# A change to a kernel

A Trainium2 kernel in Tile. Each change is traced through the code before it is run; then its result is given, and at the end why.

## The inputs

From the reference program:

~~~python
kernel_name = 'mk_cond_seq_d2_seqx_r4_a9ae1b'
~~~

The reference program's inputs, by name, type and shape:

~~~text
x: float32 [4, 512, 512]
itok_B_17_1546: int32 [4]
itok_B_1_2: int32 [4]
_lenS: int32 [4]
L0_cond_Wq: float32 [512, 512]
L0_cond_Wk: float32 [512, 512]
L0_cond_Wv: float32 [512, 512]
L0_cond_Wp: float32 [512, 512]
L0_cond_bp: float32 [512]
L0_cond_cW1: float32 [512, 2048]
L0_cond_cb1: float32 [2048]
L0_cond_cW2: float32 [2048, 512]
L0_cond_cb2: float32 [512]
L0_cond_mW1: float32 [1024, 2048]
L0_cond_mb1: float32 [2048]
L0_cond_mW2: float32 [2048, 512]
L0_cond_mb2: float32 [512]
L1_cond_W_down: float32 [3, 512, 256]
L1_cond_b_down: float32 [3, 256]
L1_cond_W_up: float32 [3, 256, 512]
L1_cond_b_up: float32 [3, 512]
L1_cond_ln_w: float32 [3, 512]
L1_cond_ln_b: float32 [3, 512]
~~~

## The kernel

This version passes the check below. Parts that the changes do not touch are left out, as marked.

~~~python
from contextlib import ExitStack
import concourse.bass as bass
import concourse.tile as tile
from concourse import mybir
from concourse.masks import make_identity
from concourse._compat import with_exitstack
F32 = mybir.dt.float32
I32 = mybir.dt.int32
AF = mybir.ActivationFunctionType
ALU = mybir.AluOpType
AX = mybir.AxisListType
PSUM = bass.MemoryType.PSUM
DRAM = bass.MemoryType.DRAM
@with_exitstack
def kernel_body(
    ctx: ExitStack,
    tc: tile.TileContext,
    x: bass.AP,
    codes: bass.AP,
    stream: bass.AP,
    Wq: bass.AP,
    Wk: bass.AP,
    Wv: bass.AP,
    Wp: bass.AP,
    bp: bass.AP,
# ... lines 26 to 40 left out
):
    nc = tc.nc
    B, T, V = x.shape
    HID = cW1.shape[1]
    E, _, BN = W_down.shape
    P = 128
    NT = T // P
    NV = V // P
    NH = HID // P
    NB = BN // P
    HH = HID // 2
    SCALE = float(V) ** -0.5
    EPS = 1e-5
    FIRST_C = (2, 1, 5, 6, 7, 3, 4)
    FIRST = (1, 5, 6, 7, 2, 3, 4)
    SECOND = (3, 1, 5, 6, 7, 2, 4)
    const = ctx.enter_context(tc.tile_pool(name="const", bufs=1))
    small = ctx.enter_context(tc.tile_pool(name="small", bufs=4))
    spill = ctx.enter_context(tc.tile_pool(name="spill", bufs=1, space=DRAM))
    psum = ctx.enter_context(tc.tile_pool(name="psum", bufs=8, space=PSUM))
    def bank(name):
        return psum.tile([P, 512], F32, tag="bank", name=name)
    hidden = [const.tile([P, 8, 512], F32, name=f"hidden{i}") for i in range(4)]
    big = [hidden[i // 2][:, 4 * (i % 2) : 4 * (i % 2) + 4, :] for i in range(8)]
    cms = [const.tile([P, 4, 512], F32, name=f"cms{i}") for i in range(2)]
    mod = [const.tile([P, 4, 512], F32, name=f"mod{i}") for i in range(2)]
    wide = const.tile([P, 8, 512], F32, name="wide")
    slot = [wide[:, 4 * i : 4 * i + 4, :].rearrange("p c n -> p (c n)") for i in range(2)]
    slot += [const.tile([P, 2048], F32, name=f"slot{i}") for i in range(2, 8)]
    wslot = [const.tile([P, 2048], F32, name=f"wslot{i}") for i in range(4)]
    part = const.tile([P, 4, 512], F32, name="part")
    first = const.tile([P, 2, 512], F32, name="first")
    evacs = [0]
    def evacuate(dst, src):
        evacs[0] += 1
        if evacs[0] % 2:
            i = nc.vector.tensor_copy(dst, src)
            if evacs[0] < 20:
                tc.keep_in_program_order(i)
        else:
            nc.scalar.copy(dst, src)
    def weight(engines, src, dst):
        w = dst.rearrange("p (c n) -> p c n", c=4)
        n = 4 // len(engines)
        rows = src.rearrange("(h c p) n -> h p c n", c=n, p=P)
        for i, eng in enumerate(engines):
            eng.dma_start(out=w[:, n * i : n * (i + 1), :], in_=rows[i])
        return w
    def quarters(src, dst, eng):
        w = dst.rearrange("p (c n) -> p c n", c=4)
        for r, k in QUARTERS:
            rows, columns = slice(256 * r, 256 * r + 256), slice(256 * k, 256 * k + 256)
            eng.dma_start(
                out=w[:, 2 * r : 2 * r + 2, columns],
                in_=src[rows, columns].rearrange("(c p) n -> p c n", p=P),
            )
        return w
    QUARTERS = ((0, 0), (0, 1), (1, 0), (1, 1))
    wq = quarters(Wq, slot[0], nc.sync)
    wk = quarters(Wk, slot[1], nc.scalar)
    ident = const.tile([P, P], F32, name="ident")
    make_identity(nc, ident)
    def load_x(b, eng, dst):
        eng.dma_start(out=dst, in_=x[b].rearrange("(t p) v -> p t v", p=P))
        return dst
    def rows_of(t):
        return t.rearrange("p (c n) -> p c n", c=4)
    def load_squares(src, dst, eng):
        squares = src.rearrange("(i r) (d a c) -> a r d i c", r=32, a=4, c=32)
        for a in range(4):
            tc.keep_in_program_order(eng.dma_start(
                out=dst[32 * a : 32 * a + 32].rearrange("p d (i c) -> p d i c", c=32),
                in_=squares[a],
            ))
        return dst
    x_places = (big[0], big[1], rows_of(slot[6]), rows_of(slot[7]))
    x_rows = [load_x(b, nc.sync, x_places[b]) for b in range(2)]
    wp = weight((nc.sync, nc.sync), Wp, slot[3])
    wv = load_squares(Wv, rows_of(slot[2]), nc.sync)
    x_squares = []
    bias_src = (bp, cb1, cb2, mb1, mb2)
    counts = [v.shape[0] // P for v in bias_src]
    nbias = sum(counts)
    bias_rows = const.tile([nbias, P], F32, name="bias_rows")
    at = 0
    for v, n in zip(bias_src, counts):
        nc.gpsimd.dma_start(
            out=bias_rows[at : at + n, :], in_=v.rearrange("(c p) -> c p", p=P)
        )
        at += n
    bias = const.tile([P, nbias], F32, name="bias")
    def load_bias():
        bias_ps = bank("bias_ps")
        nc.tensor.transpose(bias_ps[:, :nbias], bias_rows, ident[:nbias, :nbias])
        nc.vector.tensor_copy(bias, bias_ps[:, :nbias])
    starts = [sum(counts[:i]) for i in range(len(counts))]
    bp_c, cb1_c, cb2_c, mb1_c, mb2_c = (
        bias[:, s : s + n] for s, n in zip(starts, counts)
    )
    pos_i = const.tile([P, NV], I32, name="pos_i")
    nc.gpsimd.iota(pos_i, pattern=[[P, NV]], base=0, channel_multiplier=1)
    code_i = const.tile([P, B], I32, name="code_i")
    nc.gpsimd.dma_start(out=code_i, in_=codes.partition_broadcast(P))
    str_i = const.tile([P, B], I32, name="str_i")
    nc.gpsimd.dma_start(out=str_i, in_=stream.partition_broadcast(P))
    eps = const.tile([P, 1], F32, name="eps")
    nc.vector.memset(eps, EPS)
    touched = const.tile([P, 1], F32, name="touched")
    nc.scalar.copy(touched, eps)
    zeros = const.tile([P, P], F32, name="zeros")
    nc.vector.memset(zeros, 0.0)
    idle_ps = bank("idle_ps")
    for _ in range(8):
        nc.tensor.matmul(idle_ps[:, :P], lhsT=zeros, rhs=zeros, start=True, stop=True)
    def weight_sums(a11, a12, a21, a22, s1, s2, s3, s4, eng=None):
        eng = eng or nc.gpsimd
        eng.tensor_tensor(s1, a21, a22, ALU.add)
        eng.tensor_tensor(s2, s1, a11, ALU.subtract)
        eng.tensor_tensor(s3, a11, a21, ALU.subtract)
        eng.tensor_tensor(s4, a12, s2, ALU.subtract)
    def token_sums(b11, b12, b21, b22, t1, t2, t3, t4, eng=None, pinned=False):
        eng = eng or nc.vector
        for out_, one, two in ((t1, b12, b11), (t2, b22, t1), (t3, b22, b12), (t4, b21, t2)):
            i = eng.tensor_tensor(out_, one, two, ALU.subtract)
            if pinned:
                tc.keep_in_program_order(i)
    def flat(t):
        return t.rearrange("p c n -> p (c n)")
# ... lines 169 to 172 left out
    c1_outer = [spill.tile([P, 3, 2, 2, 256], F32, name=f"c1_outer{u}") for u in range(2)]
    c1_inner = {
        (p, u): spill.tile([P, n], F32, name=f"c1_inner_{p}_{u}")
# ... lines 176 to 178 left out
    def load_c1(u):
        for m in range(2):
            raw = slot[4 + m].rearrange("p (c h n) -> p c h n", c=4, h=2)
            for h in range(2):
                at = h * HH + m * 512 + u * 256
                nc.gpsimd.dma_start(
                    out=raw[:, :, h, :],
                    in_=cW1[:, at : at + 256].rearrange("(c p) n -> p c n", p=P),
                )
    def expand_c1(u, then):
        raw = [t.rearrange("p (c h n) -> p c h n", c=4, h=2) for t in slot[4:6]]
        to = slot[1][:, 1024:].rearrange("p (k n) -> p k n", k=4)
        inner_sums = [to[:, k] for k in range(4)]
        weight_sums(
            raw[0][:, 0, 0, :], raw[0][:, 1, 0, :], raw[1][:, 0, 0, :], raw[1][:, 1, 0, :], *inner_sums
        )
        nc.gpsimd.dma_start(out=c1_inner[1, u], in_=slot[1][:, 1024:])
        yield
        spaces = (slot[1][:, :1024], flat(part)[:, :1024], flat(part)[:, 1024:], flat(first))
        sums = [t.rearrange("p (m c n) -> p m c n", m=2, c=2) for t in spaces]
        for m in range(2):
# ... lines 200 to 206 left out
        nc.gpsimd.dma_start(out=outer[:, 2048:], in_=flat(first))
        yield
        s1 = sums[0]
        weight_sums(s1[:, 0, 0, :], s1[:, 0, 1, :], s1[:, 1, 0, :], s1[:, 1, 1, :], *inner_sums)
        nc.gpsimd.dma_start(out=c1_inner[5, u], in_=slot[1])
        yield
    def c1_plain(p, g, m):
        k, o = C1_PLAIN[p]
        at = o * HH + m * 512 + g * 256
        return cW1[k * 256 : (k + 1) * 256, at : at + 256].rearrange("(c p) n -> p c n", p=P)
    def expand_c1_late(raws, sums):
        units = [(p, u) for p in C1_KEPT for u in range(2)]
        def block_of(i):
            return raws[i % 4].rearrange("p (m c n) -> p m c n", m=2, c=2)
        def load(i):
            p, u = units[i]
            raw = block_of(i)
            if p in C1_SUM:
                nc.gpsimd.dma_start(out=raw, in_=c1_outer[u][:, C1_SUM[p]])
            else:
                for m in range(2):
                    nc.gpsimd.dma_start(out=raw[:, m], in_=c1_plain(p, u, m))
        def begin():
            for i in range(min(4, len(units))):
                load(i)
        def rest():
            for i, (p, u) in enumerate(units):
                raw = block_of(i)
                to = sums[i % 4].rearrange("p (k n) -> p k n", k=4)
                weight_sums(
                    raw[:, 0, 0], raw[:, 0, 1], raw[:, 1, 0], raw[:, 1, 1],
                    *(to[:, k] for k in range(4)),
                )
                if i + 4 < len(units):
                    load(i + 4)
                nc.gpsimd.dma_start(out=c1_inner[p, u], in_=sums[i % 4])
                yield
        return begin, rest()
    PLAIN = {1: (0, 0), 2: (1, 0), 4: (1, 1)}
    def kept(name, units):
        return {
            (p, u): spill.tile([P, 1024 if p in PLAIN else 2048], F32, name=f"{name}_{p}_{u}")
            for p in range(1, 8)
            for u in range(units)
        }
# ... lines 252 to 254 left out
    def block(t):
        return t.rearrange("p (c n) -> p c n", c=4)
    def sums_of(t):
        return t.rearrange("p (k c n) -> p k c n", k=4, c=2)
    def inner_sums(a, to):
        s = sums_of(to)
        weight_sums(
            a[:, 0:2, :P], a[:, 2:4, :P], a[:, 0:2, P:], a[:, 2:4, P:],
            s[:, 0], s[:, 1], s[:, 2], s[:, 3],
        )
# ... lines 265 to 277 left out
    def expand(unit, raw, pairs, last, then):
        src, is_first, dst, u = unit
# ... lines 280 to 285 left out
        def tt(out_, a, b, op):
            nc.gpsimd.tensor_tensor(out_, a, b, op)
        def keep(p, t):
            nc.gpsimd.dma_start(out=dst[p, u], in_=t)
# ... lines 290 to 292 left out
        def plain(*blocks):
            for p, a, t in blocks:
                inner_sums(a, t[:, 1024:])
                keep(p, t[:, 1024:])
                yield
        def fourth(s4, t):
            inner_sums(s4, t[:, 1024:])
            nc.gpsimd.dma_start(out=block(dst[3, u][:, :1024]), in_=s4)
            nc.gpsimd.dma_start(out=dst[3, u][:, 1024:], in_=t[:, 1024:])
            yield
        def full(*sums):
            for p, t in sums:
                inner_sums(block(t[:, :1024]), t[:, 1024:])
                keep(p, t)
                yield
        if last is not None:
            yield from plain((2, a12, one), (1, a11, three), (4, a22, two))
            tt(block(last), a12, s2, ALU.subtract)
            then()
            yield from full((5, one), (7, three), (6, two))
            yield from fourth(block(last), one)
        else:
            yield from plain((2, a12, one))
            tt(a12, a12, s2, ALU.subtract)
            yield from fourth(a12, three)
            yield from plain((1, a11, two), (4, a22, one))
            then()
            yield from full((5, one), (7, three), (6, two))
    def expand_all(units, raw, pairs, last, end=None):
        if last is None:
            load_raw(*units[0][:2], units[0][3], raw)
        for n, unit in enumerate(units):
            def then():
                if n + 1 < len(units):
                    load_raw(*units[n + 1][:2], units[n + 1][3], raw)
                elif end is not None:
                    end()
            yield from expand(unit, raw, pairs, last, then)
    m1_units = [(mW1, True, m1_kept, u) for u in range(4)]
    m2_units = [(mW2, False, m2_kept, u) for u in range(2)]
    def expansion():
        c2_units = [(cW2, False, c2_kept, u) for u in range(2)]
        load_c1(0)
        yield from expand_c1(0, lambda: load_c1(1))
        yield from expand_c1(1, lambda: load_raw(cW2, False, 0, slot[4:6]))
        constants()
        yield from expand_all(
            c2_units + m1_units, slot[4:6], (flat(part), slot[3], slot[1]), flat(first)
        )
    def late_expansion():
        spaces = (flat(mod[0]), flat(mod[1]), slot[0])
        quarters = lambda tiles: [t[:, at : at + 1024] for t in tiles for at in (0, 1024)]
        begin, rest = expand_c1_late(quarters(slot[6:8]), quarters(spaces[:2]))
        yield from expand_all(m2_units, slot[6:8], spaces, None, begin)
        yield from rest
    def inner_weights(src, is_first, store, p, u):
        w = next_weights()
        if p not in PLAIN:
            nc.sync.dma_start(out=w, in_=store[p, u])
        else:
            h, o = PLAIN[p]
            a = block(w[:, :1024])
            if is_first:
                at = o * HH + u * 256
                nc.sync.dma_start(
                    out=a,
                    in_=src[h * V : (h + 1) * V, at : at + 256].rearrange("(c p) n -> p c n", p=P),
                )
            else:
                for i in range(2):
                    at = h * HH + i * HH // 2 + u * 256
                    nc.sync.dma_start(
                        out=a[:, 2 * i : 2 * i + 2, :],
                        in_=src[at : at + 256, o * 256 : o * 256 + 256].rearrange(
                            "(c p) n -> p c n", p=P
                        ),
                    )
            nc.sync.dma_start(out=w[:, 1024:], in_=store[p, u])
        a, s = block(w[:, :1024]), sums_of(w[:, 1024:])
        return {
# ... lines 373 to 375 left out
    def steps(gen, n):
        for _ in range(n):
            next(gen, None)
    expanding = expansion()
    def transposed(get, dst, finish=None):
        begin_transposed(get, dst, finish)()
    def begin_transposed(get, dst, finish=None):
# ... lines 383 to 388 left out
        def end():
            for d in range(4):
                if finish is None:
                    evacuate(dst[:, d, :], ps[d])
                else:
                    finish(d, ps[d])
        return end
    def chunks(t):
        return lambda c: t[:, c, :]
    def into(t):
        return lambda d, ps: evacuate(t[:, d, :], ps)
    w_qk, w_vp = cms
    pos = const.tile([P, NV], F32, name="pos")
    code = const.tile([P, B], F32, name="code")
    ex = const.tile([P, B], F32, name="ex")
    wrap = const.tile([P, B], F32, name="wrap")
    ex_v = const.tile([P, B], F32, name="ex_v")
    ex_bn = const.tile([P, B], F32, name="ex_bn")
    idx_e = const.tile([P, B], I32, name="idx_e")
    idx_d = const.tile([P, B, NV], I32, name="idx_d")
    idx_u = const.tile([P, B, NB], I32, name="idx_u")
    target = const.tile([P, B, NV], F32, name="target")
# ... lines 411 to 426 left out
    def add(dst, a, b):
        nc.vector.tensor_tensor(dst, a, b, ALU.add)
    def block_operands(v0, v1, space, pinned=False):
        t12, t34 = (t.rearrange("p (k c) n -> p k c n", k=2) for t in space)
        b11, b12, b21, b22 = v0[:, 0:2, :], v1[:, 0:2, :], v0[:, 2:4, :], v1[:, 2:4, :]
        t1, t2, t3, t4 = t12[:, 0], t12[:, 1], t34[:, 0], t34[:, 1]
        token_sums(b11, b12, b21, b22, t1, t2, t3, t4, pinned=pinned)
        return {1: b11, 2: b21, 3: b22, 4: t4, 5: t1, 6: t2, 7: t3}
    def minus(out_, one, two):
        nc.vector.tensor_tensor(out_, one, two, ALU.subtract)
    def second_operand(v0, v1, space):
        t12, t34 = (t.rearrange("p (k c) n -> p k c n", k=2) for t in space)
        t1, t2, t3, t4 = t12[:, 0], t12[:, 1], t34[:, 0], t34[:, 1]
        def take(half, at, ps, beside=None):
            c, n = at
            into_ = slice(2 * half + c.start, 2 * half + c.stop)
            nc.scalar.copy(v1[:, into_, n], ps)
            if half == 0:
                minus(t1[:, c, n], ps, v0[:, into_, n])
            else:
                minus(t2[:, c, n], ps, t1[:, c, n])
                minus(t3[:, c, n], ps, v1[:, c, n])
            if beside is not None:
                beside()
            if half == 1:
# ... lines 452 to 457 left out
    temps = [0]
    def seven(rows, matmuls, keep, order, then=None, copy=nc.scalar.copy, at=None):
        w, x, y, c1, c15 = ([None] * rows for _ in range(5))
        def space():
            temps[0] += 1
            k = temps[0] % 4
            return wslot[3][:, 512 * k : 512 * k + 512] if at is None else at[:, k, :]
        for p in order:
            for r in range(rows):
# ... lines 467 to 472 left out
                if p == 1:
                    c1[r] = space()
                    copy(c1[r], ps)
                elif p == 5:
                    c15[r] = space()
# ... lines 478 to 493 left out
    def pair_product(lhs, rhs, out, bias_c=None, beside=None, then=None, at=None):
        def matmuls(p, r, ps, first_):
            for c in range(2):
                nc.tensor.matmul(
                    ps,
                    lhsT=lhs[p][:, c, r * P : (r + 1) * P],
                    rhs=rhs[p][:, c, :],
                    start=(first_ and c == 0),
                    stop=(c == 1),
                    skip_group_check=True,
                )
        def keep(r, place, ps):
            o, k = place
            dst = out[k][:, 2 * o + r, :]
            if bias_c is None:
                nc.scalar.copy(dst, ps)
            else:
                nc.scalar.activation(dst, ps, AF.Identity, bias=bias_c[:, 2 * o + r : 2 * o + r + 1])
            if beside is not None:
                beside(r, place, ps)
        seven(2, matmuls, keep, (1, 2, 5, 6, 7, 4, 3), then, at=at)
    def halves(t):
        return t[:, 0:2, :256], t[:, 2:4, :256], t[:, 0:2, 256:], t[:, 2:4, 256:]
    def left_operand(t, s):
        a11, a12, a21, a22 = halves(t)
        s1, s2, s3, s4 = (s[:, k] for k in range(4))
        return {1: a11, 2: a12, 3: s4, 4: a22, 5: s1, 6: s2, 7: s3}
    def left_sums(t, s):
        with tc.high_priority():
            weight_sums(*halves(t), *(s[:, k] for k in range(4)))
    def right_operand(t, s):
        b11, b21, b12, b22 = halves(t)
        t1, t2, t3, t4 = (s[:, k] for k in range(4))
        return {1: b11, 2: b21, 3: b22, 4: t4, 5: t1, 6: t2, 7: t3}
    def right_from_psum(t, s, copy=True):
        t1, t2, t3, t4 = (s[:, k] for k in range(4))
        def finish(d, ps):
            if copy:
                nc.scalar.copy(t[:, d, :], ps)
            c = d % 2
            if d < 2:
                minus(t1[:, c], ps[:, 256:], t[:, c, :256])
            else:
                minus(t2[:, c], ps[:, 256:], t1[:, c])
                minus(t3[:, c], ps[:, 256:], t[:, c, 256:])
                minus(t4[:, c], ps[:, :256], t2[:, c])
        return finish
    def small_product(
        lhs, rhs, keep, then=None, copy=nc.scalar.copy, order=(1, 5, 6, 2, 7, 3, 4)
    ):
        def matmuls(p, _, ps, first_):
            v = ps.rearrange("p (j n) -> p j n", j=2)
            for j in range(2):
                for c in range(2):
                    nc.tensor.matmul(
                        v[:, j, :],
                        lhsT=lhs[p][:, c, j * P : (j + 1) * P],
                        rhs=rhs[p][:, c, :],
                        start=(first_ and j == 0 and c == 0),
                        stop=(c == 1),
                        skip_group_check=True,
                    )
        seven(
            1, matmuls, lambda _, place, ps: keep(*place, ps.rearrange("p (j n) -> p j n", j=2)),
            order, then, copy,
        )
    def sums_in(t):
        return t.rearrange("p (k c n) -> p k c n", k=4, c=2)
    def right_sums(t, w):
        b11, b21, b12, b22 = halves(t)
        t3, t4, t2, t1 = halves(w)
        for out_, one, two in ((t1, b12, b11), (t2, b22, t1), (t3, b22, b12), (t4, b21, t2)):
            nc.gpsimd.tensor_tensor(out_, one, two, ALU.subtract)
        return {1: b11, 2: b21, 3: b22, 4: t4, 5: t1, 6: t2, 7: t3}
    def folded(lhs, rhs, w, s, then=None, order=(1, 2, 5, 6, 7, 3, 4)):
        s1, s2, s3, s4 = (s[:, k] for k in range(4))
        held = []
        def keep(half, columns, ps):
            if (half, columns) == (0, 0):
                held.append(ps)
                return
            if (half, columns) == (1, 1):
                nc.scalar.copy(w[:, 0:2, :256], held.pop())
            nc.scalar.copy(w[:, 2 * half : 2 * half + 2, 256 * columns : 256 * columns + 256], ps)
            if (half, columns) == (1, 1):
                held.append(ps)
            elif (half, columns) == (0, 1):
                minus(s3, w[:, 0:2, :256], ps)
                minus(s2, held[0], s3)
                add(s1, held[0], w[:, 0:2, 256:])
            elif (half, columns) == (1, 0):
                minus(s4, ps, s2)
        small_product(lhs, rhs, keep, then, order=order)
        return left_operand(w, s)
    xT_kept = [spill.tile([P, 4, 512], F32, name=f"xT_kept{b}") for b in range(B)]
    attn_kept = [spill.tile([P, 4, 512], F32, name=f"attn_kept{b}") for b in range(B)]
    def softmax(k, lhs, rhs, then):
        got = {}
        def keep(half, key_half, ps):
            got[half, key_half] = ps
            if (half, 1 - key_half) not in got:
                return
            blocks = (got[half, 0], got[half, 1])
            tops = small.tile([P, 2, 2], F32, name="tops")
            for i, blk in enumerate(blocks):
                nc.vector.tensor_reduce(tops[:, :, i], blk, AX.X, ALU.max)
            top = small.tile([P, 2], F32, name="top")
            nc.vector.tensor_reduce(top, tops, AX.X, ALU.max)
            low = small.tile([P, 2], F32, name="low")
            nc.scalar.activation(low, top, AF.Copy, scale=-SCALE)
            totals = small.tile([P, 2, 2], F32, name="totals")
            rows = mod[k][:, 2 * half : 2 * half + 2, :]
            for j in range(2):
                for i, blk in enumerate(blocks):
                    nc.scalar.activation(
                        rows[:, j, 256 * i : 256 * i + 256], blk[:, j, :], AF.Exp,
                        bias=low[:, j : j + 1], scale=SCALE, accum_out=totals[:, j, i : i + 1],
                    )
            total = small.tile([P, 2], F32, name="total")
            nc.vector.tensor_reduce(total, totals, AX.X, ALU.add)
            inv = small.tile([P, 2], F32, name="inv")
            nc.vector.reciprocal(inv, total)
            for j in range(2):
                nc.scalar.activation(
                    rows[:, j, :], rows[:, j, :], AF.Copy, scale=inv[:, j : j + 1]
                )
        small_product(lhs, rhs, keep, then, nc.vector.tensor_copy if k else nc.scalar.copy)
    def beside_u(s, u):
        held = {}
        def take(r, place, ps):
            o, k = place
            s1, s2, s3, s4 = (s[k][:, i, r] for i in range(4))
            def lower(ps):
                minus(s2, ps[:, 256:], s3)
                add(s1, ps[:, 256:], u[k][:, r, 256:])
                minus(s4, ps[:, :256], s2)
            if o == 0:
                minus(s3, ps[:, :256], u[k][:, r, 256:])
                if k == 1:
                    lower(held[r])
            elif k == 0:
                lower(ps)
            else:
                held[r] = ps
        return take
    lhs_vp = None
    next_operands = None
    def places(pair):
        return big[2 + 2 * pair : 4 + 2 * pair], (big[6:8], big[0:2])[pair]
    def first_operand(pair):
        xT, t_x = places(pair)
        return begin_transposed(
            chunks(x_rows[2 * pair]), xT[0], right_from_psum(xT[0], sums_in(flat(t_x[0])))
        )
    def both_operands(pair):
        xT, _ = places(pair)
        operands, take = second_operand(*xT, mod)
        beside = right_from_psum(xT[1], sums_in(flat(places(pair)[1][1])), copy=False)
        transposed(
            chunks(x_rows[2 * pair + 1]), xT[1],
# ... lines 654 to 660 left out
    def keep_turned(pair):
        for k in range(2):
            nc.scalar.dma_start(out=xT_kept[2 * pair + k], in_=places(pair)[0][k])
    def turn_squares(k):
        xT, t_x = places(1)
        nc.vector.transpose(xT[k], x_squares[k])
        x_rows.append(load_x(2 + k, nc.sync, x_places[2 + k]))
        b11, b21, b12, b22 = halves(xT[k])
        t = sums_in(flat(t_x[k]))
        token_sums(b11, b12, b21, b22, *(t[:, i] for i in range(4)))
    wq_t, wk_t, s_q, t_k = big[4], big[5], sums_in(wslot[0]), sums_in(wslot[1])
    lhs_q, rhs_k = left_operand(wq_t, s_q), right_operand(wk_t, t_k)
    def turned_quarter(w, r, k):
        ps = bank("tr_ps")
        for j in range(2):
            for i in range(2):
                at = 256 * j + P * i
                nc.tensor.transpose(
                    ps[:, at : at + P], w[:, 2 * r + i, (2 * k + j) * P : (2 * k + j + 1) * P], ident
                )
        return ps.rearrange("p (j n) -> p j n", j=2)
    kept_quarters = []
    def both_quarters(r, k):
        of_q, of_k = turned_quarter(wq, r, k), turned_quarter(wk, r, k)
        place = slice(2 * k, 2 * k + 2), slice(256 * r, 256 * r + 256)
        nc.scalar.copy(wq_t[:, place[0], place[1]], of_q)
        if r == 0:
            nc.vector.tensor_copy(wk_t[:, place[0], place[1]], of_k)
        else:
            nc.scalar.copy(wk_t[:, place[0], place[1]], of_k)
        s1, s2, s3, s4 = (s_q[:, i] for i in range(4))
        t1, t2, t3, t4 = (t_k[:, i] for i in range(4))
# ... lines 693 to 707 left out
    lhs_qk = folded(
        lhs_q, rhs_k, w_qk, sums_in(slot[0]),
        {
            1: [lambda r=r, k=k: both_quarters(r, k) for r, k in QUARTERS[2:]],
            6: [lambda: ends.append(first_operand(0))],
            7: [lambda: ends[0]()],
        },
    )
    load_bias()
    begun = both_operands(0)
    for pair in range(B // 2):
        s0, s1 = 2 * pair, 2 * pair + 1
        xT, t_x = places(pair)
        t_x = [sums_in(flat(t)) for t in t_x]
        u = big[4 - 2 * pair : 6 - 2 * pair]
        attn = big[6:8]
        s_u = [sums_in(wslot[k]) for k in range(2)]
        s_x = [sums_in(wslot[k]) for k in (2, 0)]
        t_p = t_x
        then = {}
        wv_t = mod[0]
        left_sums(x_rows[s0], s_x[0])
        if pair:
            s_x[1] = sums_in(flat(attn[1]))
            left_sums(x_rows[s1], s_x[1])
        if pair == 0:
            with tc.high_priority():
                rhs_wp = right_sums(wp, w_vp)
            steps(expanding, 2)
            s_v = sums_in(slot[2])
            def turn_wv():
                nc.vector.transpose(wv_t, wv)
                weight_sums(*halves(wv_t), *(s_v[:, k] for k in range(4)), nc.vector)
            then[7] = [turn_wv]
        pair_product(lhs_qk, begun, u, beside=beside_u(s_u, u), then=then)
        if pair == 0:
            lhs_vp = folded(
                left_operand(wv_t, s_v), rhs_wp, w_vp, s_v, order=(1, 5, 6, 2, 7, 3, 4)
            )
        steps(expanding, 6 if pair else 4)
        pT, mix = u, xT
        if pair == 0:
            for b in range(2, B):
                nc.scalar.copy(x_places[b][:, 0, :1], u[1][:, 3, :1])
                x_squares.append(load_squares(x[b], x_places[b], nc.sync))
        def turn(k):
            transposed(lambda t: mod[k][:, t, :], pT[k], right_from_psum(pT[k], t_p[k]))
        for k in range(2):
            softmax(
                k, left_operand(u[k], s_u[k]), right_operand(xT[k], t_x[k]),
                {7: [lambda: turn(0)]} if k else None,
            )
            if k == 0 and pair == 0:
                left_sums(x_rows[s1], s_x[1])
        for k in range(2):
            if k == 0:
                def keep(half, tokens, ps):
                    nc.scalar.copy(
                        mix[0][:, 2 * half : 2 * half + 2, 256 * tokens : 256 * tokens + 256], ps
                    )
            else:
                operands, take = second_operand(*mix, mod)
                held = []
                def keep(half, tokens, ps):
                    if (half, tokens) == (1, 1):
                        held.append(ps)
                        return
                    take(half, (slice(0, 2), slice(256 * tokens, 256 * tokens + 256)), ps)
                    if (half, tokens) == (0, 1):
                        take(1, (slice(0, 2), slice(256, 512)), held[0])
            small_product(
                left_operand(x_rows[s0 + k], s_x[k]), right_operand(pT[k], t_p[k]), keep,
                {7: [lambda: turn(1)]} if k == 0 else None,
                nc.scalar.copy if k else nc.vector.tensor_copy,
            )
            if pair == 0:
                turn_squares(k)
            steps(expanding, 6)
        then = {}
        if pair == 0:
            keep_turned(1)
# ... lines 789 to 794 left out
    def next_weights():
        turns[0] += 1
        return wslot[turns[0] % len(wslot)]
    def inner(matmuls, out, width, bias_c=None, tmp=first):
# ... lines 799 to 805 left out
        def product_of(q):
            ps = bank(f"i{q}")
            return matmuls(q, ps)
        def plus(dst, ps, other, o=None):
            if bias_c is None or o is None:
                nc.vector.tensor_tensor(dst, ps, other, ALU.add)
            else:
                nc.vector.scalar_tensor_tensor(
                    dst, ps, bias_c[:, o : o + 1], other, ALU.add, ALU.add
                )
        p1 = product_of(1)
        nc.scalar.copy(c1, p1)
        p5 = product_of(5)
        plus(z21, product_of(6), c1)
# ... lines 820 to 826 left out
    def inner_operands(t, half, sums, eng=None, pinned=False):
        b11, b12 = t[:, :half, :256], t[:, :half, 256:]
        b21, b22 = t[:, half:, :256], t[:, half:, 256:]
        t1, t2, t3, t4 = sums
        token_sums(b11, b12, b21, b22, t1, t2, t3, t4, eng, pinned)
        return {1: b11, 2: b21, 3: b22, 4: t4, 5: t1, 6: t2, 7: t3}
    def gelu(block, half, bias_c, tiles):
        for t in tiles:
            nc.scalar.activation(
                block[:, t, :], block[:, t, :], AF.Gelu,
                bias=bias_c[:, 8 * half + t : 8 * half + t + 1],
            )
    def combine_first(p, h, tiles, z, bias_c):
# ... lines 840 to 854 left out
        elif p == 4:
            add(h21, z, h21)
            gelu(h[2], 1, bias_c, span)
    in_rows = [t.rearrange("p (c n) -> p c n", c=4) for t in slot]
    def load_attn(pair, slots=(0, 1)):
        for k, i in enumerate(slots):
            nc.sync.dma_start(out=in_rows[i], in_=attn_kept[2 * pair + k])
    def c1_operands(slots=(0, 1, 2, 3)):
        at0, at1, t12, t34 = (in_rows[i] for i in slots)
# ... lines 864 to 866 left out
        def inner_sums(p, k, eng=None):
            s = mod[1][:, 2 * k : 2 * k + 2, :].rearrange("p a (b n) -> p (a b) n", b=2)
            t = operands[p]
            s1, s2, s3, s4 = (s[:, i : i + 1, :] for i in range(4))
            if eng is None:
                return inner_operands(t, 1, [s1, s2, s3, s4], pinned=True)
            c11, c12, c21, c22 = t[:, :1, :256], t[:, :1, 256:], t[:, 1:, :256], t[:, 1:, 256:]
            eng.tensor_tensor(s1, c12, c11, ALU.subtract)
            eng.tensor_tensor(s2, c22, s1, ALU.subtract)
            eng.tensor_tensor(s3, c22, c12, ALU.subtract)
            eng.tensor_tensor(s4, c21, s2, ALU.subtract)
            return {1: c11, 2: c21, 3: c22, 4: s4, 5: s1, 6: s2, 7: s3}
        def minus(out_, one, two):
            tc.keep_in_program_order(nc.vector.tensor_tensor(out_, one, two, ALU.subtract))
        minus(t1, b12, b11)
        def rest():
            minus(t2, b22, t1)
            yield
            minus(t3, b22, b12)
            minus(t4, b21, t2)
            yield
        return operands, inner_sums, rest()
    def fetch(out, in_):
        tc.keep_in_program_order(nc.sync.dma_start(out=out, in_=in_))
    def c1_two_level(p, h, rhs, after, beside):
        a = []
        for g in range(2):
# ... lines 894 to 896 left out
            else:
# ... lines 898 to 908 left out
                if p not in C1_BESIDE:
                    fetch(out=w[:, 1024:], in_=c1_inner[p, g])
            a.append(w.rearrange("p (k n) -> p k n", k=8))
        if p in C1_BESIDE:
            for out_, one, two, op in (
# ... lines 914 to 919 left out
        def halves_of(ps):
            return ps.rearrange("p (j n) -> p j n", j=2)
        def matmuls(q, g, ps, first_):
            for j in range(2):
                nc.tensor.matmul(
                    halves_of(ps)[:, j, :],
                    lhsT=a[g][:, at_[q], j * P : (j + 1) * P],
                    rhs=rhs[q][:, 0, :],
                    start=(first_ and j == 0),
                    stop=True,
                    skip_group_check=True,
                )
        def keep(g, place, ps):
            o, t = place
            first_tile, tokens = 4 * o + 2 * g, slice(256 * t, 256 * t + 256)
            tiles = slice(first_tile, first_tile + 2)
            h11, h12, h21, h22 = (b[:, tiles, tokens] for b in h)
            z = halves_of(ps)
            if p == 2:
                nc.scalar.copy(h11, z)
            elif p == 1:
                nc.scalar.copy(h21, z)
                add(h11, z, h11)
            elif p == 5:
                nc.scalar.copy(h22, z)
            elif p in (3, 4):
                dst = {3: h12, 4: h21}[p]
                add(dst, z, dst)
                if place in ((0, 1), (1, 0)):
                    i, half = {3: (1, 0), 4: (2, 1)}[p]
                    gelu(h[i], half, cb1_c, (first_tile, first_tile + 1))
            else:
                add(h21, z, h21)
                nc.gpsimd.tensor_tensor({6: h12, 7: h22}[p], h22, h21, ALU.add)
            if p == 7 and place in ((0, 1), (1, 0)):
                gelu(h[3], 1, cb1_c, (first_tile, first_tile + 1))
        then = {6: [beside], 7: [beside], 4: [beside]} if beside is not None and p != 2 else {}
        if p == 4:
            then[2] = [lambda: after(p, 0)]
        copy = nc.vector.tensor_copy if p in (3, 4) else nc.scalar.copy
        seven(2, matmuls, keep, (1, 5, 6, 2, 7, 3, 4), then, copy, at=mod[0])
        if p == 5:
            gelu(h[0], 0, cb1_c, range(8))
# ... lines 963 to 966 left out
    def c1_layer(h, rhs, after, more, beside):
# ... lines 968 to 970 left out
        def prepare(i):
            if i < len(two):
                ready[two[i]] = inner_sums(two[i], i % 2, nc.gpsimd if more else None)
        prepare(0)
        for p in FIRST_C:
            if p in two:
# ... lines 977 to 979 left out
                if more:
                    next(rest, None)
                yield
                continue
            for g in range(2):
# ... lines 985 to 1001 left out
                for t in range(4):
# ... lines 1003 to 1008 left out
                    if p == 2:
                        nc.scalar.copy(h[0][:, 4 * g + t, :], ps)
                    else:
                        combine_first_tile(p, h, 4 * g + t, ps, cb1_c)
                if p == 2:
                    next(rest, None)
                after(p, g)
                if more:
                    beside()
                yield
    def combine_first_tile(p, h, t, ps, bias_c):
        h11, h12, h21, h22 = (b[:, t, :] for b in h)
        if p == 6:
            add(ps, ps, h21)
            add(h12, ps, h22)
            nc.scalar.copy(h21, ps)
        elif p == 7:
            add(ps, ps, h21)
            add(h22, ps, h22)
            nc.scalar.copy(h21, ps)
            gelu(h[3], 1, bias_c, (t,))
        else:
# ... lines 1031 to 1034 left out
    def m1_operands():
        at0, at1, t1, t2 = in_rows[:4]
        def operand(p):
            if p == 5:
                nc.vector.tensor_tensor(t1, at1, at0, ALU.subtract)
            elif p == 6:
                nc.vector.tensor_tensor(t2, cms[1], t1, ALU.subtract)
            elif p == 7:
                nc.vector.tensor_tensor(at1, cms[1], at1, ALU.subtract)
            elif p == 4:
                nc.vector.tensor_tensor(t1, cms[0], t2, ALU.subtract)
            return {1: at0, 5: t1, 6: t2, 7: at1, 2: cms[0], 3: cms[1], 4: t1}[p]
        def operands(i):
            sums = slot[4 + i % 2].rearrange("p (k c n) -> p k c n", k=4, c=2)
            return inner_operands(operand(FIRST[i]), 2, [sums[:, k] for k in range(4)])
        return operands
    def m1_layer(h, operands, rhs, after):
        for i, p in enumerate(FIRST):
# ... lines 1053 to 1055 left out
            for g in range(2):
                a = []
                for j in range(2):
                    a.append(inner_weights(mW1, True, m1_kept, p, 2 * g + j))
                def matmuls(q, ps):
                    out_ps = ps.rearrange("p (j n) -> p j n", j=2)
                    for j in range(2):
                        for c in range(2):
                            nc.tensor.matmul(
                                out_ps[:, j, :],
                                lhsT=a[j][q][:, c, :],
                                rhs=now[q][:, c, :],
                                start=(c == 0),
                                stop=(c == 1),
                            )
                    return out_ps
# ... lines 1072 to 1077 left out
                after(p, g)
                yield
    def outer(out_, one, two, tiles):
        i = nc.vector.tensor_tensor(out_[:, tiles, :], one[:, tiles, :], two[:, tiles, :], ALU.subtract)
        tc.keep_in_program_order(i)
    LOW, HIGH = slice(0, 4), slice(4, 8)
# ... lines 1084 to 1086 left out
        def operands(i, eng=None):
            s = [
                slot[(6, 4)[i % 2] + k].rearrange("p (k c n) -> p k c n", k=2, c=4)
                for k in range(2)
            ]
            t = {1: h11, 3: h22, 5: t1, 7: t3, 6: t2, 2: h21, 4: t4}[SECOND[i]]
            return inner_operands(t, 4, [s[k // 2][:, k % 2] for k in range(4)], eng, pinned=True)
        def differences(kind, tiles):
            out_, one, two = {
                1: (t1, h12, h11), 2: (t2, h22, t1), 3: (t3, h22, h12), 4: (t4, h21, t2)
            }[kind]
            outer(out_, one, two, tiles)
# ... lines 1099 to 1116 left out
        def begin():
            if not busy:
                differences(3, LOW)
# ... lines 1120 to 1122 left out
        operands, differences, _, ready, begin = made
# ... lines 1124 to 1144 left out
            def matmuls(q, ps):
                for k in range(4):
                    nc.tensor.matmul(
                        ps[:, :256],
                        lhsT=a[k // 2][q][:, k % 2, :],
                        rhs=now[q][:, k, :],
                        start=(k == 0),
                        stop=(k == 3),
                    )
                return ps[:, :256]
# ... lines 1155 to 1171 left out
    def blocks_of(pair_tiles):
        return [pair_tiles[s][:, 2 * o : 2 * o + 2, :] for o, s in ((0, 0), (0, 1), (1, 0), (1, 1))]
    PLACE = {6: (0, 1), 7: (1, 1), 2: (0, 0), 4: (1, 0)}
    def c_last(pair):
        def last(p, c, z):
            if p == 5:
                return
            o, s = PLACE[p]
            one, two = {6: (c[1], c[3]), 7: (c[2], c[3]), 2: (c[0], z), 4: (c[2], z)}[p]
            for d in range(2):
                nc.vector.scalar_tensor_tensor(
                    cms[s][:, 2 * o + d, :], one[:, d, :],
                    target[:, 2 * pair + s, 2 * o + d : 2 * o + d + 1], two[:, d, :],
                    ALU.add, ALU.add,
                )
        return last
    def m_last(p, c, z):
        def y(o, s):
            return cms[s][:, 2 * o : 2 * o + 2, :]
        if p == 5:
            for at, t in (((0, 0), c[0]), ((0, 1), c[3]), ((1, 1), c[3])):
                add(y(*at), y(*at), t)
            return
        done = y(*PLACE[p])
        add(done, done, {6: c[1], 7: c[2]}.get(p, z))
        nc.vector.tensor_scalar(done, done, 0.0, 1.0, ALU.max, ALU.min)
        if p == 7:
            add(y(1, 0), y(1, 0), c[2])
# ... lines 1200 to 1202 left out
    def gathered(dst, rows, idx):
        nc.gpsimd.indirect_dma_start(
            out=dst,
            out_offset=None,
            in_=rows,
            in_offset=bass.IndirectOffsetOnAxis(ap=idx, axis=0),
        )
    bu_rows = b_up.rearrange("e (k o) -> (e k) o", o=1)
    def load_adapter(b, w, aff):
# ... lines 1212 to 1214 left out
        bd = small.tile([P, NB], F32, name="bd")
        bu = small.tile([P, NV], F32, name="bu")
# ... lines 1217 to 1227 left out
    def with_bias(y, bu, y1):
        for c in range(NV):
            nc.scalar.activation(y1[:, c, :], y[:, c, :], AF.Identity, bias=bu[:, c : c + 1])
    def down(y, wd, bd, g, n, tokens=slice(0, 512)):
        ps = bank("down_ps")[:, : tokens.stop - tokens.start]
        for c in range(NV):
            nc.tensor.matmul(
                ps,
                lhsT=wd[:, c, n * P : (n + 1) * P],
                rhs=y[:, c, tokens],
                start=(c == 0),
                stop=(c == NV - 1),
            )
        nc.scalar.activation(g[:, n, tokens], ps, AF.Gelu, bias=bd[:, n : n + 1])
# ... lines 1242 to 1259 left out
    def pinned(i):
        tc.keep_in_program_order(i)
    def root(mv, pin=None):
        rstd = small.tile([P, 1], F32, name="rstd")
        i = nc.scalar.activation(rstd, mv[:, 1:2], AF.Sqrt, bias=eps)
        if pin is not None:
            pin(i)
        return rstd
    def shifted(b, h, rstd, aff, t, eng):
        nc.scalar.activation(h, h, AF.Copy, scale=rstd)
        nc.gpsimd.tensor_tensor(h, h, aff[:, 1, :], ALU.add)
        eng.dma_start(out=out[b, t * P : (t + 1) * P, :], in_=h)
    def normalised(b, h, ps, aff, t, eng):
        stats = small.tile([P, 6], F32, name="stats")
        nc.vector.bn_stats(stats, ps)
        mv = small.tile([P, 2], F32, name="mv")
# ... lines 1276 to 1284 left out
    def adapter(b, y, loaded, g, rows, y1, eng):
        wd, wu, bd, bu, aff = loaded
        for n in range(NB):
            down(y, wd, bd, g, n)
            yield
        with_bias(y, bu, y1)
        yield
        for t in range(NT):
            normalised(b, rows[:, t, :], up_product(g, wu, y1, t), aff, t, eng)
            yield
    def last_adapter(b, y, loaded, g, rows, y1, eng):
# ... lines 1296 to 1300 left out
        def scaled(t, pieces, mv):
            for columns, ps in pieces:
                pinned(nc.vector.scalar_tensor_tensor(
                    rows[:, t, columns], ps, mv[:, 0:1], aff[:, 0, columns],
                    ALU.subtract, ALU.mult,
                ))
            rstd = root(mv, pinned)
            pinned(nc.vector.reciprocal(rstd, rstd))
            return rstd
        def finish(t, columns, rstd, eng):
            h = rows[:, t, columns]
            pinned(nc.vector.scalar_tensor_tensor(
                h, h, rstd, aff[:, 1, columns], ALU.mult, ALU.add
            ))
            eng.dma_start(out=out[b, t * P : (t + 1) * P, columns], in_=h)
        before = lambda: None
        for t in range(NT):
            stats = small.tile([P, 2, 6], F32, name="stats")
            mv = small.tile([P, 2], F32, name="mv")
# ... lines 1320 to 1337 left out
                def before(t=t, h=h):
                    pinned(nc.vector.tensor_tensor(h, h, aff[:, 1, :], ALU.add))
                    eng.dma_start(out=out[b, t * P : (t + 1) * P, :], in_=h)
# ... lines 1341 to 1346 left out
    def next_hidden():
        h11, h12, h21, h22 = turned
        turned[:] = [h22, h11, h21, h12]
        return list(turned)
# ... lines 1351 to 1353 left out
    for pair in range(B // 2):
# ... lines 1355 to 1358 left out
        for _ in c1_layer(h, c1_rhs, made[2], final, lambda: steps(extra, 1)):
            if not final:
                steps(between, 2)
        for _ in between:
# ... lines 1363 to 1365 left out
        def beside_c2(i, pair=pair):
            if i == 4:
                load_attn(pair)
            elif i == 6:
                m1_rhs.append(m1_made(0))
        for _ in second_layer(made, cW2, c2_kept, blocks_of(cms), c_last(pair), None, beside_c2):
# ... lines 1372 to 1375 left out
        def with_input(s, pair=pair):
            tc.keep_in_program_order(nc.gpsimd.dma_start(out=in_rows[3], in_=xT_kept[2 * pair + s]))
            for d in range(4):
                tc.keep_in_program_order(
                    nc.gpsimd.tensor_tensor(
                        cms[s][:, d, :], cms[s][:, d, :], in_rows[3][:, d, :], ALU.add
                    )
                )
        for i, _ in enumerate(m1_layer(h, m1_made, m1_rhs[0], made[2])):
# ... lines 1385 to 1388 left out
        for _ in between:
# ... lines 1390 to 1396 left out
        def load(s, first_slot, pair=pair, loads=loads):
            loads[s] = load_adapter(2 * pair + s, slot[first_slot], slot[first_slot + 1])
        def adapt(s, space, eng, pair=pair, loads=loads, kind=adapter):
            return kind(2 * pair + s, cms[s], loads[s], *space, eng)
        def adapters(adapt=adapt):
            for s in (1, 0):
                yield from adapt(s, (first, part, cms[s]), nc.gpsimd)
        next_rhs = []
        def beside_m2(i, pair=pair, final=final, load=load):
            if final:
                if i == 3:
                    load(1, 2)
                elif i == 4:
                    load(0, 0)
            elif i == 5:
                load_attn(pair + 1)
            elif i == 6:
                next_rhs.append(c1_operands())
                load(1, 4)
        one = None
        for i, _ in enumerate(
            second_layer(made, mW2, m2_kept, blocks_of(mod), m_last, mb2_c, beside_m2)
        ):
# ... lines 1420 to 1431 left out
_INS = [
# ... lines 1433 to 1455 left out
def kernel(**inputs):
# ... lines 1457 to 1461 left out
    for name in _INS:
        a = np.ascontiguousarray(inputs[name])
        arrays[f"in_{name}"] = a
        args.append(
            nc.dram_tensor(
# ... lines 1467 to 1469 left out
    out = nc.dram_tensor("out_0", tuple(inputs["x"].shape), F32, kind="ExternalOutput").ap()
# ... lines 1471 to 1475 left out
~~~

## The check

Each version is built for the chip and then run in the instruction-level simulator with its race detector on. The run must end, and the outputs must be finite and agree with the reference within bounds. A version can fail by a data race, a semaphore race, a deadlock, NaN or inf, wrong values, a read of memory that it has not written, or a refusal by the build. The simulator fills memory that was never written with NaN and refuses most reads of bytes that still belong to an earlier tile. Tile gives a tile its slot at its first write; tiles of one tag take their slots in the order in which the code first writes them, while other ready work may be reordered; a deadlock over slots is found when the kernel is built. The race detector takes semaphore waits and drains, with what follows from them, as order. Queue order serves between TensorE's matmuls and transposes, except in the row-tile case below; on another engine it does not order a compute instruction's write after an earlier compute instruction's read, whatever the distance. It also counts as data races, when nothing orders them, two engines on one PSUM bank and 32-partition quadrant, reads included; two matmuls from different row tiles of one tiling mode into one bank and quadrant; and two Pool instructions in which different Q7 cores both read or both write the same 16 partitions, the cores being counted from each operand's start partition. A wait on an engine's compute instruction covers its earlier compute instructions. Most reads of SBUF or PSUM bytes last written under another tensor's name are refused, padding included.

## Change 1, to the kernel above

~~~diff
--- before.py
+++ after.py
@@ -112,12 +112,18 @@
                 out=dst[32 * a : 32 * a + 32].rearrange("p d (i c) -> p d i c", c=32),
                 in_=squares[a],
             ))
-        return dst
+            yield
     x_places = (big[0], big[1], rows_of(slot[6]), rows_of(slot[7]))
     x_rows = [load_x(b, nc.sync, x_places[b]) for b in range(2)]
     wp = weight((nc.sync, nc.sync), Wp, slot[3])
-    wv = load_squares(Wv, rows_of(slot[2]), nc.sync)
-    x_squares = []
+    wv = rows_of(slot[2])
+    for _ in load_squares(Wv, wv, nc.sync):
+        pass
+    x_squares = x_places[2:4]
+    def later_squares():
+        for b in range(2, B):
+            yield from load_squares(x[b], x_places[b], nc.scalar)
+    squares_later = later_squares()
     bias_src = (bp, cb1, cb2, mb1, mb2)
     counts = [v.shape[0] // P for v in bias_src]
     nbias = sum(counts)
@@ -569,6 +575,8 @@
         s1, s2, s3, s4 = (s[:, k] for k in range(4))
         held = []
         def keep(half, columns, ps):
+            if w is w_vp:
+                next(squares_later, None)
             if (half, columns) == (0, 0):
                 held.append(ps)
                 return
@@ -609,6 +617,7 @@
                         rows[:, j, 256 * i : 256 * i + 256], blk[:, j, :], AF.Exp,
                         bias=low[:, j : j + 1], scale=SCALE, accum_out=totals[:, j, i : i + 1],
                     )
+            next(squares_later, None)
             total = small.tile([P, 2], F32, name="total")
             nc.vector.tensor_reduce(total, totals, AX.X, ALU.add)
             inv = small.tile([P, 2], F32, name="inv")
@@ -746,10 +755,6 @@
             )
         steps(expanding, 6 if pair else 4)
         pT, mix = u, xT
-        if pair == 0:
-            for b in range(2, B):
-                nc.scalar.copy(x_places[b][:, 0, :1], u[1][:, 3, :1])
-                x_squares.append(load_squares(x[b], x_places[b], nc.sync))
         def turn(k):
             transposed(lambda t: mod[k][:, t, :], pT[k], right_from_psum(pT[k], t_p[k]))
         for k in range(2):
~~~

### Trace

1. The diff, hunk by hunk.
 - `load_squares`: `return dst` becomes `yield` inside the `for a in range(4)` loop, so the function is now a generator.
 - Set-up: `wv` becomes `rows_of(slot[2])` with the generator drained on `nc.sync`. `x_squares` becomes `x_places[2:4]`, which views slot[6] and slot[7]. `squares_later` is a generator over b = 2, 3 on `nc.scalar`.
 - `folded.keep`: `next(squares_later, None)` when `w is w_vp`.
 - `softmax.keep`: `next(squares_later, None)` after the exponentials.
 - Pair loop: the block with `nc.scalar.copy(x_places[b][:, 0, :1], ...)` and the sync-queue loads is removed.
 No PSUM tile, pool tag or tile shape is changed.

2. Does the weight load still happen? Calling a generator does nothing until it is iterated, and `for _ in load_squares(Wv, wv, nc.sync): pass` runs a = 0, 1, 2, 3. Each trip issues one DMA into partitions 32a to 32a+31 of slot[2] and then yields. The fifth request ends the loop. The same four DMAs are issued at the same place as before, and `wv` names the same view that `turn_wv` transposes. Nothing is lost here.

3. How many DMAs does `squares_later` hold? `x_places` has four entries and the pair loop makes `B // 2` trips, with `places(pair)` indexing two cases, so B is 4. Then b = 2 gives four DMAs and b = 3 gives four, eight in all. The `yield` stands after the `dma_start`, so request n issues DMA n. Eight requests issue all eight, and no extra one is needed to release the last.

4. Requests from `folded`. The first call has `w = w_qk`, which is `cms[0]`, while `w_vp` is `cms[1]`. The identity test is false, so nothing is consumed. The second call passes `w_vp` itself, so the test is true. The request is the first thing in `keep`, ahead of the `(0, 0)` early return, so every call counts. The places are (0,0), (0,1), (1,0), (1,1). The body of `seven` is partly left out, but `held.append` on (0,0), `held.pop()` on (1,1) and the later `held[0]` only work if each place arrives once. That makes four requests: x[2] with a = 0 to 3, all into slot[6].

5. Requests from `softmax`. `keep` returns early when `(half, 1 - key_half) not in got`, so the new line is reached only at the second block of each half, twice per call. For pair 0, k = 0 gives requests 5 and 6 (x[3], a = 0, 1) and k = 1 gives requests 7 and 8 (a = 2, 3), into slot[7]. The total is 4 + 4 = 8. In pair 1 the generator is exhausted, and the default `None` absorbs that, so no stray DMA overwrites slot[7] later.

6. Are the squares complete in program order before being read? `turn_squares(0)` runs after the first attention product, and `turn_squares(1)` after the second. Both follow both softmax calls, hence all eight issues. `nc.vector.transpose(xT[k], x_squares[k])` reads `x_places[2 + k]`, which is the tile the DMAs wrote under its own name. The four pieces cover 4 × 32 = 128 partitions and, in the free axis, d = 4 by i = 16 by c = 32, or 2048 elements, the whole row. No unwritten byte is read.
 The Trainium skill's DMA page says that issue order on one queue is not completion order and that the full semaphore count is what shows landing. Tile tracks each DMA as a writer of that tile and makes the transpose wait for it, and the following `load_x(2 + k, nc.sync, ...)` wait for the transpose. The queue change from sync to scalar therefore leaves read-after-write and write-after-read on semaphores.

7. What did the removed `nc.scalar.copy` protect? It wrote one column of slot[6] and slot[7] from `u[1]`, values which the DMAs then overwrote. It served as a delay, holding the loads until `u` existed. Is there any earlier user of slot[6] or slot[7] that now meets the earlier DMA? The printed early users are slot[0] and slot[1] (Wq, Wk), slot[2] (Wv), slot[3] (Wp), and the expansion's `slot[4:6]`, `flat(part)`, `slot[3]`, `slot[1]`, `flat(first)`. `late_expansion` takes `slot[6:8]` but belongs after. Even an unseen user would be tracked as a tile access. The removed copy was also a reader of `u[1]`, and its going only drops a constraint.

8. Operand legality on the new queue. The ACT queue is HWDGE. Source and destination are both F32, so no cast or accumulate is asked for, both of which would need GpSimd. The destination's partitions come from dim 0 alone (`p`, 32 of them), and the later dims d, i, c stay within the row. Descriptors: 32 × 4 × 16 = 2048 runs of 128 bytes, split over 16 engines as the slowest dim is 32. That is 128 each, far below 65,535. No DMA transpose is involved, so the cross-stream corruption rule does not apply.

9. Can the pinned DMAs on the scalar queue form a cycle? `tc.keep_in_program_order` now holds eight scalar-queue DMAs among the copies and exponentials. A cycle needs a DMA to wait on something later in the program. The first four write slot[6], whose visible earlier accesses are none, and the next four write slot[7], likewise. They take no PSUM bank. In `folded.keep`, the issue comes before the copy that drains the place's bank, but since the DMA waits for nothing later, the drain follows. In `softmax` it comes after the four exponentials of that half and before the reduction on VectorE, with the final scaling still free to proceed. Since these DMAs wait for nothing later and take no bank, their pins likely close no loop with slot waits. A stall is possible, a deadlock is not shown.

10. Neighbours in `softmax`: `totals` (from `accum_out`) is read by `nc.vector.tensor_reduce`, with the DMA between touching neither. The small pool's tags and first-write order are unchanged. `got` blocks in PSUM keep the same readers. No bank is newly shared.

11. Names: `squares_later`, `x_places`, `B` and `x` are all bound before the first `keep` runs. `w_vp` is bound by `w_qk, w_vp = cms` before either `folded` call. `x_squares[k]` on a tuple slice with k = 0, 1 is in bounds. The old `append` calls sit in the removed block, so no printed line appends to a tuple.

12. Weighing. No fault was found. The riskiest new access is the last quarter of x[3], issued at the second half of the k = 1 softmax and read by `turn_squares(1)`. It is closed by the count of eight, by `yield` following `dma_start`, and by Tile's tracked wait in front of `nc.vector.transpose(xT[k], x_squares[k])`. What remains open is the hidden part of `seven` and how the pins interact with the scheduler. The forecast is that this version passes.

Verdict before the run: it passes the check (chance of passing: 88 in 100).

### Result

The version passed the check.

## Why change 1 passed

A near version read memory that it had not written, or went out of bounds:

~~~text
RuntimeError: Attempt to read data for sbuf tensor slot7_80 (id: 20) accessed memory that's partially uninitialized
~~~

From that version to this one:

~~~diff
--- before.py
+++ after.py
@@ -576,4 +576,6 @@
         held = []
         def keep(half, columns, ps):
+            if w is w_vp:
+                next(squares_later, None)
             if (half, columns) == (0, 0):
                 held.append(ps)
@@ -582,6 +584,4 @@
                 nc.scalar.copy(w[:, 0:2, :256], held.pop())
             nc.scalar.copy(w[:, 2 * half : 2 * half + 2, 256 * columns : 256 * columns + 256], ps)
-            if w is w_vp:
-                next(squares_later, None)
             if (half, columns) == (1, 1):
                 held.append(ps)
~~~

The eight square loads are now paid out one per `next(squares_later, None)`, so the place that could break is the count. `softmax`'s `keep` reaches its request twice per call, which gives four over the two calls of pair 0. The other four must come from the `folded` call whose `w` is `w_vp`. There the request stands before `if (half, columns) == (0, 0):` and its `return`, so all four places count. Four and four issue x[2] and x[3] whole before `turn_squares` reads them with `nc.vector.transpose(xT[k], x_squares[k])`.

The near version put the request after the early return. The (0, 0) call then issued nothing, leaving three plus four, seven in all before the transposes. Loads go out in order, so the missing one is the last: x[3] with a = 3, partitions 96 to 127 of `slot[7]`. `turn_squares(1)` read that tile partly unwritten, and the message names `slot7_80` as "partially uninitialized". The default `None` in `next` hides only a surplus of requests; a shortage leaves the generator unfinished and raises nothing, so nothing in the Python code complains.

The rule that a read of unwritten memory is refused comes from the check and the message; the count comes from the code.

On a chip. No chip run of this version is shown, and a pass in the simulator leaves that open.

The trace in hindsight. Steps 3 to 6 decided it: eight DMAs, four requests from `folded` "ahead of the `(0, 0)` early return", four from `softmax`, all before the transposes. The near run confirms this count, since moving that request by one return left slot7 partly unwritten. Step 4 rested on the printed uses of `held`, with the body of `seven` partly left out; the pass settles that doubt. Step 9's argument on pinned DMAs was open about the scheduler, and the pass shows that the build found no deadlock. Step 7 relied on Tile tracking for unseen users of slot[6] and slot[7]; the pass shows no fault there.

To carry over. When loads are moved into a generator advanced by `next(gen, None)` inside callbacks, count the requests that are reached on every early-return path against the number of yields, and check that the last load is issued before the first read of its tile.
